# A change to a kernel

A Trainium2 kernel in raw Bass. Each change is traced through the code before it is run; then its result is given, and at the end why.

## The inputs

From the reference program:

~~~python
kernel_name = 'mk_adaln_d1_jaxref_r8_5e3a0b'
~~~

The reference program's inputs, by name, type and shape:

~~~text
L0_attn_x: float32 [4, 1024, 128]
L0_attn_W_q: float32 [128, 128]
L0_attn_W_k: float32 [128, 128]
L0_attn_W_v: float32 [128, 128]
L0_attn_W_o: float32 [128, 128]
L0_ffn_sg: float32 [352, 128]
L0_ffn_su: float32 [352, 128]
L0_ffn_sd: float32 [128, 352]
L0_ffn_rg: float32 [7, 352, 128]
L0_ffn_ru: float32 [7, 352, 128]
L0_ffn_rd: float32 [7, 128, 352]
L0_ffn_wr: float32 [7, 128]
L0_ffn_rb: float32 [7]
L0_c: float32 [4, 128]
L0_wmod: float32 [128, 768]
~~~

## The kernel

This version passes the check below. Parts that the changes do not touch are left out, as marked.

~~~python
from contextlib import ExitStack
import numpy as np
import concourse.bass as bass
from concourse import mybir
F32 = mybir.dt.float32
BF16 = mybir.dt.bfloat16
I32 = mybir.dt.int32
F32R = mybir.dt.float32r
ALU = mybir.AluOpType
ACT = mybir.ActivationFunctionType
AX = mybir.AxisListType
B, S, D = 4, 1024, 128
NH, DK = 16, 8
HQ = 4
NG = NH // HQ
NQ = B * NG
T = 128
TB = S // T
NT = B * TB
CH = 512
NP = 3
RUNS = ((0, NP), (0, 2), (0, 1))
KR = sum(b - a for a, b in RUNS) * DK
HG = 64
KS = HG - NP
HC = HQ // 2
VW = 32
NE, NI = 7, 352
EX = NE + 1
IC = [(0, 128), (128, 128), (256, 96)]
EPS = 1e-5
# ... lines 32 to 37 stand in the diff
GT = NT // GRP
GC = GB * S // CH
NC = GRP * GC
STG = (TOP * GB * S + NE * (T - 1)) // T
ST = GRP * STG
RW = D + 2 * NE
SB = 4
SU = 3 * SB
CST, _at = {}, 0
for _name, _w in (("before", T), ("ones", T), ("steps", GT), ("tiles", STG), ("token", NT), ("pad", RW), ("spare", ST)):
# ... lines 48 to 50 left out
STEPS = [(c, k, max(0, k - CG * c) * T) for c in range(S // CH) for k in range(CG * (c + 1))]
NS = len(STEPS)
HEAD_BANKS = [
    [(0, 0, T, True), (2, 0, 3 * T, True)],
    [(1, 0, 2 * T, True), (5, CH, 2 * T, True)],
    [(3, 0, CH, True)],
    [(4, CH, T, True), (6, CH, 3 * T, True)],
    [(7, CH, CH, True)],
] + [[(q, 0, CH, False)] for q in range(CG, TB)]
assert TB == 2 * CG == 8 and sum(w for bank in HEAD_BANKS for _, _, w, _ in bank) == T * TB * (TB + 1) // 2
# ... lines 61 to 75 stand in the diff
            total += STEP_COST + CH - q0
            slots.append((total, s * SLOTS + j))
    plan, at = [], 0
    for k, (_, group, kind, h, what) in enumerate(near + far):
        slot = next((x for end, x in slots if at < end * whole / total), NS * SLOTS - 1)
        if near and k == len(near) + min(3, len(far)):
            plan.append((slot, "shift", n + 1, None, None))
        plan.append((slot, kind, group, h, what))
        at += piece_cost(kind, what)
    if near and not far:
        plan.append((8 * SLOTS, "shift", n + 1, None, None))
    units = {NQ - 2: range(4), NQ - 1: range(4, 2 * (B - 1))}.get(n, ())
    if units:
        order = [("turn", units[0])]
        for u in units[1:]:
            order += [("turn", u), ("project", u - 1)]
        order.append(("project", units[-1]))
        first = 3 * SLOTS if n == NQ - 2 else 2
        plan += [(first + k * (NS * SLOTS - first - 2) // len(order), kind, n, None, u)
                 for k, (kind, u) in enumerate(order)]
    out = []
    for x in range(NS * SLOTS):
        if x == 3 * SLOTS and n:
            out.append((x, "norm", n - 1, None, 1))
        if x == 7 * SLOTS:
            out.append((x, "norm", n, None, 0))
# ... lines 102 to 124 stand in the diff
    with ctx:
        def sb(name, shape, dt=F32, at=None):
            return (at or ctx).enter_context(nc.sbuf_tensor(name, shape, dt))
        def sem(name):
            return ctx.enter_context(nc.semaphore(name))
# ... lines 130 to 155 left out
        oT = sb("oT", [D, 2, CH])
        wr = sb("wr", [D, NE])
        hT = sb("hT", [D, 2, CH])
        att = ExitStack()
        v_all = sb("v_all", [T, NQ, TB, HQ * DK], at=att)
# ... lines 161 to 168 stand in the diff
        leftmax = [sb(f"leftmax{m}", [T, HQ, TB - CG], at=att) for m in range(3)]
        mparts = [sb(f"mparts{m}", [HQ * TB, NP, T], BF16, at=att) for m in range(3)]
        mrest = sb("mrest", [HQ * TB, T], at=att)
        mneg = sb("mneg", [HQ * TB, T], at=att)
        junk = sb("junk", [T, RING, CH], at=att)
        outT = sb("outT", [128, 2, CH], at=att)
        recip = sb("recip", [T, CG, HQ], at=att)
        pre = ExitStack()
        wq = sb("wq", [D, 2, D], at=pre)
        wk = sb("wk", [D, 2, D], at=pre)
        wv = sb("wv", [D, D], at=pre)
        c_t = sb("c_t", [D, B], at=pre)
        c_s = sb("c_s", [D, B], at=pre)
        c_b = sb("c_b", [D, B, 128], at=pre)
        wmod = sb("wmod", [D, 6, D], at=pre)
# ... lines 184 to 190 stand in the diff
        ws_lo = sb("ws_lo", [D, 2, NI], F32R, at=att)
        w_raw = sb("w_raw", [D, 2, 2, NI], at=att)
        wds = sb("wds", [128, len(IC), D], at=att)
        wds_gated = sb("wds_gated", [128, B, len(IC), D], at=att)
        gtmp = outT
        att.close()
        moe = ctx
        rows = sb("rows", [T, NT, RW], at=moe)
# ... lines 199 to 237 left out
        ps = ctx.enter_context(nc.psum_tensor("ps", [128, 8, CH], F32))
# ... lines 239 to 243 left out
        s_ones = sem("s_ones")
# ... lines 245 to 268 left out
        s_sum = sem("s_sum")
# ... lines 270 to 273 left out
        s_v_free = sem("s_v_free")
        s_parts = sem("s_parts")
        s_spill = [sem(f"s_spill{m}") for m in range(2)]
        s_qk_in = [sem(f"s_qk_in{m}") for m in range(3)]
# ... lines 278 to 283 stand in the diff
        s_mparts = sem("s_mparts")
        s_m_in = [sem(f"s_m_in{m}") for m in range(3)]
        s_scores = sem("s_scores")
        s_exp = sem("s_exp")
# ... lines 288 to 355 left out
            return i + r // 3
        def ring_bank(x):
            return 5 + x % RING
        def ring_written(eng, x):
# ... lines 360 to 366 stand in the diff
                body((n - 1) // 3, (n - 1) % 3 + 1)
        def slot_steps(eng, first, last, body):
            for s in range(first, last + 1):
                body(0, s)
# ... lines 371 to 375 left out
        FIRST_PART = (slice(0, TB), slice(TB, NT))
# ... lines 377 to 382 left out
        def needs(eng, semaphore, value):
            if not (isinstance(value, int) and value <= 0):
                eng.wait_ge(semaphore, value)
        @block.sync
        def _(sp):
            sp.dma_start(c_t[:], c_d).then_inc(s_c, 16)
            xv = x_d.rearrange("(t p) d -> p t d", p=T)
            for b in range(B):
                sp.dma_start(xs[:, b * TB:(b + 1) * TB, :], xv[:, b * TB:(b + 1) * TB, :]).then_inc(s_x[b], 16)
            for dst, src in ((wo[:], wo_d), (tri[:], tri_d), (wr[:], wr_d),
                             (rb[:], rb_d[0:1, :].to_broadcast((128, NE))), (cst[:], cst_d)):
                sp.dma_start(dst, src).then_inc(s_in, 16)
# ... lines 395 to 408 stand in the diff
                k = ks_d[n].rearrange("p (d j g) s -> g (p d) j s", j=HC, g=2)
                for g in range(2):
                    at = g * HG
                    for first, stop in RUNS:
# ... lines 413 to 419 stand in the diff
            def load_shift(i, r):
                m = r % 3
                sp.wait_ge(s_mparts, quad(i, r) + 1)
                for g in range(2):
                    for p in range(NP):
                        row = g * HG + KS + p
                        sp.dma_start(qa[m][row:row + 1, :].rearrange("o (a t) -> o a t", t=T),
                                     mparts[m][g * HC * TB:(g + 1) * HC * TB, p, :]).then_inc(s_m_in[m], 16)
            UNIT = 16 * 2 * NP
            for b in range(B):
                spill(b)
                if b < 2:
                    sp.wait_ge(s_spill[b % 2], UNIT)
                    load_quad(0, b)
            for m in range(2):
                sp.wait_ge(s_spill[m], B // 2 * UNIT)
            load_shift(0, 0)
            sp.dma_start(w_raw[:, 0, 0, :], sw_g_d[0, :, :]).then_inc(s_ws_in, 16)
            sp.dma_start(w_raw[:, 0, 1, :], sw_u_d[0, :, :]).then_inc(s_ws_in, 16)
            for c, (i0, w) in enumerate(IC):
                sp.dma_start(wds[0:w, c, :], sw_d_d[0, i0:i0 + w, :]).then_inc(s_wds, 16)
            def body(i, r):
                n = quad(i, r)
                if not (isinstance(i, int) and n + 2 >= NQ):
                    if not (isinstance(i, int) and n == 0):
                        sp.wait_ge(s_scores, n * (2 * NS))
# ... lines 446 to 448 left out
                if isinstance(i, int) and n == NQ - 2:
                    pad0, _ = CST["pad"]
                    sp.wait_ge(s_in, 16 * 5)
                    sp.dma_start(slot_d.rearrange("(t p) c -> p t c", p=T),
                                 cst[:, pad0:pad0 + RW].unsqueeze(1).to_broadcast((T, ST, RW))).then_inc(s_pad_out, 16)
            quads(sp, body)
            def load_expert(e):
                if e == 0:
                    sp.wait_ge(s_ws_lo, 1)
                elif e >= 2:
                    sp.wait_ge(s_wlo, e - 1)
                sp.dma_start(w_raw[:, e % 2, 0, :], sw_g_d[1 + e, :, :]).then_inc(s_wraw[e % 2], 16)
# ... lines 461 to 467 stand in the diff
                load_expert(e)
            sp.wait_ge(s_scatter[0], 16 * TOP * GT)
            def load_rows(i, r):
                at = tile(i, r, -SB - 1)
                if at:
                    t, j, times = at
                    needs(sp, s_rowT, t - SB + 1)
                    needs(sp, s_meta, t - SB + 1)
                    sp.dma_start(srow[:, j, :], slot_d[bass.ds(t * T, T), :]).then_inc(s_srow[j], 16)
            stop = (ST - SB - 1) // SU
            second = (STG - SB - 1) // SU
# ... lines 479 to 483 left out
            sp.wait_ge(s_scatter[1], 16 * TOP * GT)
# ... lines 485 to 489 left out
            def read_results(g):
                for j in range(SB):
                    sp.wait_ge(s_y_out[j], 16 * ((STG * (g + 1) + SB - 1 - j) // SB))
                for n in range(g * GC, (g + 1) * GC):
                    for k in range(TOP):
                        sp.dma_start(y_in[k][:, n * CG:(n + 1) * CG, :], yv[k, :, n * CG:(n + 1) * CG, :]).then_inc(s_y_in[n], 16)
            def store(g):
                for n in range(g * GC, (g + 1) * GC):
                    sp.wait_ge(s_res, n + 1)
                    sp.dma_start(ov[:, n * CG:(n + 1) * CG, :], xs[:, n * CG:(n + 1) * CG, :]).then_inc(s_out, 16)
# ... lines 500 to 505 left out
            sp.wait_ge(s_out, 16 * NC)
        @block.gpsimd
        def _(pool):
# ... lines 509 to 511 left out
            for m in range(3):
                nc.gpsimd.memset(v4[m][:, :, :, DK:DK + 1], 1.0).then_inc(s_vzero, 1)
            pool.wait_ge(s_vzero, 6)
            def values(i, r):
                m = r % 3
                nc.gpsimd.tensor_copy(v4[m][:, :, :, 0:DK],
                                      v_all[:, bass.ds(quad(i, r), 1), :, :].rearrange("p n k (h d) -> p (n k) h d", h=HQ)
                                      ).then_inc(s_v4, 1)
            for n in range(2 * B):
                b, cols = n // 2, slice(n % 2 * CH, (n % 2 + 1) * CH)
                for w in range(2):
                    pool.wait_ge(s_mid, n * 2 + w + 1)
# ... lines 524 to 529 stand in the diff
                pool.wait_ge(s_raw, 4)
                pool.wait_ge(s_in, 16 * 5)
                for k, g in enumerate((gate_a, gate_b)):
                    row = g[:].rearrange("p b d -> p (b d)")
                    sign, mag = gtmp[:, 0, :], gtmp[:, 1, :]
                    nc.gpsimd.tensor_scalar(sign, row, 0.0, 2.0, ALU.is_ge, ALU.mult).then_inc(s_gsign, 1)
                    pool.wait_ge(s_gsign, 2 * k + 1)
                    nc.gpsimd.tensor_scalar(sign, sign, -1.0, None, ALU.add).then_inc(s_gsign, 1)
                    pool.wait_ge(s_gsign, 2 * k + 2)
                    nc.gpsimd.tensor_tensor(mag, row, sign, ALU.mult).then_inc(s_gmag, 1)
# ... lines 540 to 542 left out
                    nc.gpsimd.tensor_tensor(row, sign, mag, ALU.mult).then_inc(s_gates, 1)
                    pool.wait_ge(s_gates, k + 1)
                nc.gpsimd.tensor_scalar(mod2_rows[:, 1, :, :], mod2_rows[:, 1, :, :], 1.0, None, ALU.add).then_inc(s_gates, 1)
                nc.gpsimd.tensor_tensor(wo_gated[:], wo[:].unsqueeze(1).to_broadcast((D, B, D)), gate_a[:], ALU.mult).then_inc(s_wo, 1)
                pool.wait_ge(s_gates, 3)
            def shared_weights(n):
                if n == 0:
                    pool.wait_ge(s_ws_hi, 1)
                    nc.gpsimd.tensor_tensor(ws_lo[:], w_raw[:, 0, :, :], ws_hi[:].bitcast(F32), ALU.subtract).then_inc(s_ws_lo, 1)
# ... lines 552 to 556 left out
            def shift_parts(n):
                part = [mparts[n % 3][:, p, :] for p in range(NP)]
                pool.wait_ge(s_shift_free, n + 1)
                nc.gpsimd.tensor_tensor(mrest[:], mneg[:], part[0], ALU.subtract).then_inc(s_mrest, 1)
# ... lines 561 to 563 left out
                nc.gpsimd.tensor_tensor(part[2], mrest[:], part[1], ALU.subtract).then_inc(s_mparts, 1)
                pool.wait_ge(s_mparts, n + 1)
            def body(i, r):
# ... lines 567 to 571 left out
                for s, (c, k, q0) in enumerate(STEPS):
# ... lines 573 to 581 left out
                    nc.gpsimd.affine_select(out=p, in_=p, compare_op=ALU.is_ge, fill=0.0, base=0,
                                            pattern=[[0, HQ], [1, T]], channel_multiplier=-1).then_inc(s_mask, 1)
# ... lines 584 to 586 left out
            def scatter(k, t):
                nc.gpsimd.indirect_dma_start(slot_d, bass.IndirectOffsetOnAxis(ap=slot[:, k, t:t + 1], axis=0),
                                             rows[:, t, :], None).then_inc(s_scatter[t // GT], 16)
            def modulate_rows(n):
# ... lines 591 to 597 left out
                nc.gpsimd.tensor_tensor(rows[:, ts, 0:D], rows[:, ts, 0:D],
                                        mod2_rows[:, 0, b:b + 1, :].to_broadcast((T, CG, D)), ALU.add).then_inc(s_rows, 1)
# ... lines 600 to 617 left out
            def slot_step(i, r):
                at = tile(i, r, -2)
                if at:
# ... lines 621 to 626 left out
                    nc.gpsimd.tensor_tensor(s_dest[:, d:d + 1], srow[:, j, bass.ds(D + NE + e, 1)].bitcast(I32),
                                            cst[:, bass.ds(CST["spare"][0] + t, 1)].bitcast(I32), ALU.add).then_inc(s_meta, 1)
# ... lines 629 to 647 left out
            for n in range(GC, NC):
                ts = slice(n * CG, (n + 1) * CG)
                pool.wait_ge(s_y_in[n], 16 * TOP)
                nc.gpsimd.tensor_tensor(y_in[0][:, ts, :], y_in[0][:, ts, :], y_in[1][:, ts, :], ALU.add).then_inc(s_y_sum, 1)
        @block.scalar
        def _(act):
# ... lines 654 to 666 left out
            def normalise1(n):
                act.wait_ge(s_rstd, 1)
                for t in range(n * CG, (n + 1) * CG):
                    last = nc.scalar.activation(xn[:, t, :], xs[:, t, :], ACT.Identity, scale=rstd[:, t:t + 1],
                                                bias=nbias[:, t:t + 1])
                last.then_inc(s_xn, 1)
            def modulate(n):
                b, u = n // 2, n % 2
                act.wait_ge(s_tp, n + 1)
                act.sem_inc(s_seen_act, 1)
                nc.scalar.activation(hT[:, u, :], ps[:, u, :], ACT.Identity, scale=mod1[:, 0, b:b + 1],
                                     bias=mod1[:, 1, b:b + 1]).then_inc(s_hT, 1)
            def project(n):
                b, u, cols = n // 2, n % 2, slice(n % 2 * CH, (n % 2 + 1) * CH)
# ... lines 681 to 689 stand in the diff
                    v_all[:, b * NG:(b + 1) * NG, u * CG:(u + 1) * CG, :].rearrange("p g j e -> p j g e"),
                    ps[:, 6 + u, :].rearrange("p (j g e) -> p j g e", j=CG, g=NG), ACT.Copy).then_inc(s_v_free, 1)
            modulate(0)
            modulate(1)
# ... lines 694 to 701 left out
            for bank, dst in enumerate((gate_a[:], gate_b[:], mod2_rows[:, 0, :, :], mod2_rows[:, 1, :, :])):
                nc.scalar.activation(dst, ps[:, bank, :].rearrange("p (b d) -> p b d", b=B), ACT.Copy).then_inc(s_raw, 1)
            def shift_out(n):
                x = RING_INDEX["shift", n, None, None]
                neg = ps[0:HQ * TB, ring_bank(x), 0:T]
                ring_written(act, x)
                if n:
# ... lines 709 to 714 stand in the diff
                if n:
                    ring_written(act, RING_INDEX["norm", n - 1, None, c])
                nc.scalar.activation(outT[:, c, :], ps[:, 4, :], ACT.Copy).then_inc(s_outT, 1)
            def body(i, r):
                n = quad(i, r)
                first = isinstance(i, int) and n == 0
                for s, (c, k, q0) in enumerate(STEPS):
                    if not (first and s < 4):
                        act.wait_ge(s_pv, n * NS + s - 3)
                    for h in range(2):
# ... lines 725 to 730 stand in the diff
                        copy_out(i, r - 1, 1)
                    if s == 5:
                        copy_out(i, r, 0)
# ... lines 734 to 740 stand in the diff
                act.wait_ge(s_var2, g + 1)
                nc.scalar.activation(rstd[:, ts], rstd[:, ts], ACT.Sqrt).then_inc(s_std2, 1)
            def normalise(n):
                act.wait_ge(s_rstd2, 1 if n * CG < PART[0].stop else 2)
                for t in range(n * CG, (n + 1) * CG):
                    last = nc.scalar.activation(rows[:, t, 0:D], xs[:, t, :], ACT.Identity, scale=rstd[:, t:t + 1],
                                                bias=nbias[:, t:t + 1])
                last.then_inc(s_xn2, 1)
            def modulate2(n):
                b, u = n * CG // TB, n % 2
# ... lines 751 to 756 left out
                nc.scalar.activation(h2_hi[:, n * CH:(n + 1) * CH], ps[:, TURN[u], :], ACT.Identity,
                                     scale=mod2[:, 0, b:b + 1], bias=mod2[:, 1, b:b + 1]).then_inc(s_h2_hi, 1)
            def first_part(e):
                act.wait_ge(s_wraw[e % 2], 32 * (e // 2 + 1))
                nc.scalar.activation(w_hi[:, e, :, :], w_raw[:, e % 2, :, :], ACT.Copy).then_inc(s_whi, 1)
# ... lines 762 to 773 left out
            for u in range(2):
                act.wait_ge(s_ot, u + 1)
                nc.scalar.activation(oT[:, u, :], ps[:, u, :], ACT.Copy).then_inc(s_oT, 1)
# ... lines 777 to 809 left out
            def slot_step(i, r):
                at = tile(i, r, -1)
                if at:
                    t, j, _ = at
# ... lines 814 to 816 left out
                    nc.scalar.activation(h_hi[:, t2, :], ps[:, 0, 0:T], ACT.Copy).then_inc(s_h_hi, 1)
                at = tile(i, r, 0)
                if at:
                    t, j, _ = at
# ... lines 821 to 825 left out
                if at:
# ... lines 827 to 832 left out
                    nc.scalar.activation(y_s[:, j, :], ps[:, 6, 0:D], ACT.Copy, scale=s_weight[:, bass.ds(t, 1)]).then_inc(s_y, 1)
                at = tile(i, r, 1)
                if at:
                    t, j, _ = at
# ... lines 837 to 841 left out
                    nc.scalar.activation(hidT[0:w, t2, 2, :], ps[0:w, 5, 2 * T:3 * T], ACT.Copy).then_inc(s_hidT, 1)
            slot_steps(act, -1, ST + 1, slot_step)
        @block.vector
        def _(dve):
# ... lines 846 to 857 left out
            def variance(ts, done):
# ... lines 859 to 866 left out
                V.scalar_tensor_tensor(rstd[:, ts], part_a[:, ts], 0.25, part_b[:, ts], ALU.mult, ALU.add).then_inc(done, 1)
# ... lines 868 to 897 left out
            V.scalar_tensor_tensor(nbias[:, TB:NT], mean[:, TB:NT], -1.0, rstd[:, TB:NT], ALU.mult, ALU.mult).then_inc(s_rstd, 1)
            dve.wait_ge(s_rope, 32)
            for n in range(2 * B):
                b, u, cols = n // 2, n % 2, slice(n % 2 * CH, (n % 2 + 1) * CH)
                if b >= 2 and u == 0:
                    dve.wait_ge(s_spill[b % 2], 16 * 2 * NP)
                ra = [rot[:, u, w, 0, :] for w in range(2)]
                rb_ = [rot[:, u, w, 1, :] for w in range(2)]
                def products(w):
# ... lines 907 to 909 left out
                    V.tensor_tensor(ra[w], ps[:, 2 + 2 * w, :], cos[:, cols], ALU.mult)
                    V.tensor_tensor(rb_[w], ps[:, 3 + 2 * w, :], sin[:, cols], ALU.mult).then_inc(s_prod, 1)
                def rotated(w):
                    dve.wait_ge(s_prod, n * 2 + w + 3)
                    V.tensor_tensor(ra[w], ra[w], rb_[w], ALU.add).then_inc(s_sum, 1)
                def rest(w):
                    dve.wait_ge(s_hi, n * 2 + w + 1)
                    V.tensor_tensor(rb_[w], ra[w], qk_parts[:, b % 2, w, 0, cols], ALU.subtract).then_inc(s_rest, 1)
                products(0)
# ... lines 919 to 926 stand in the diff
                    last = V.tensor_tensor_reduce(out=junk[:, bank - 5, at:at + w], in0=ps[:, bank, at:at + w],
                                                  in1=tri[:, CH - w:CH], scale=1.0, scalar=LOW, op0=ALU.add, op1=ALU.max,
                                                  accum_out=rowmax[m][:, h, q:q + 1])
                    at += w
                return last
            def full_max(m):
                V.tensor_tensor(rowmax[m][:, :, CG:TB], rowmax[m][:, :, CG:TB], leftmax[m][:], ALU.max).then_inc(s_rowmax, 1)
            dve.wait_ge(s_in, 16 * 5)
# ... lines 935 to 941 stand in the diff
                    row = h % 2 * HC + h // 2
# ... lines 943 to 948 stand in the diff
                    last.then_inc(s_ring_free, 1)
                    if x == LAST_MAX[n]:
                        ring_taken(dve, x)
                        full_max(m)
                elif kind == "turn":
                    V.tensor_copy(oT[:, what % 2, :], ps[:, bank, :]).then_inc(s_ring_free, 1)
                elif kind == "project":
                    xt = xs[:, what * CG:(what + 1) * CG, :]
                    V.tensor_tensor(xt, xt, ps[:, bank, :].rearrange("p (j d) -> p j d", j=CG), ALU.add).then_inc(s_ring_free, 1)
                    ring_taken(dve, x)
                    tile_stats(what * CG, CG)
                elif kind == "norm":
# ... lines 961 to 964 left out
                    V.reciprocal(recip[:], src[:, :, :, DK]).then_inc(s_link, 1)
                    dve.wait_ge(s_link, chain[0] + 1)
                    dst = o_quads[:, c * CG:(c + 1) * CG, n:n + 1, :]
                    V.tensor_tensor(dst.rearrange("p j n (h d) -> p (j n) h d", h=HQ), src[:, :, :, 0:DK],
                                    recip[:].unsqueeze(3).to_broadcast((T, CG, HQ, DK)), ALU.mult).then_inc(s_ring_free, 1)
# ... lines 970 to 980 left out
            for u in range(2):
                n = 2 * b + u
                dve.wait_ge(s_proj, u + 1)
                V.tensor_tensor(xs[:, chunk(n), :], xs[:, chunk(n), :], ps[:, 2 + u, :].rearrange("p (j d) -> p j d", j=CG),
                                ALU.add).then_inc(s_x2, 1)
# ... lines 986 to 988 left out
            def second2(n):
                cols = slice(n * CH, (n + 1) * CH)
                dve.wait_ge(s_h2_hi, n + 1)
                dve.sem_inc(s_seen_dve, 1)
                V.tensor_tensor(h2_lo[:, cols], turned(n), h2_hi[:, cols].bitcast(F32), ALU.subtract).then_inc(s_split2, 1)
            def logits(n):
                dve.wait_ge(s_lg, n + 1)
                V.tensor_tensor(logit[:, chunk(n), :], ps[:, TURN[n % 2], 0:CG * NE].rearrange("p (j e) -> p j e", j=CG),
                                rb[:].unsqueeze(1).to_broadcast((T, CG, NE)), ALU.add).then_inc(s_lg_free, 1)
# ... lines 998 to 1002 left out
            def softmax_shift(g):
# ... lines 1004 to 1006 left out
                V.tensor_tensor(x, x, over(rsum[:], NE), ALU.subtract).then_inc(s_max7, 1)
# ... lines 1008 to 1076 left out
                link(V.tensor_tensor(passed[:], table("tiles", 1).unsqueeze(2).to_broadcast((1, STG, NE)),
                                     end[0:1, :].unsqueeze(1).to_broadcast((1, STG, NE)), ALU.is_ge))
                link(V.reduce_sum(expert_f[:], passed[:], AX.X))
                V.tensor_scalar(expert[:, g * STG:(g + 1) * STG], expert_f[:], float(NE - 1), None, ALU.min).then_inc(s_expert, 1)
            def modulate_rows(n):
# ... lines 1082 to 1086 left out
                V.tensor_tensor(rows[:, ts, 0:D], rows[:, ts, 0:D],
                                mod2_rows[:, 0, b:b + 1, :].to_broadcast((T, CG, D)), ALU.add).then_inc(s_rows_second, 1)
# ... lines 1089 to 1094 left out
            def shared_sum(n):
                dve.wait_ge(s_dn, n + 1)
                V.tensor_tensor(xs[:, chunk(n), :], xs[:, chunk(n), :], ps[:, 4, :].rearrange("p (j d) -> p j d", j=CG),
                                ALU.add).then_inc(s_shared, 1)
            def second_part(e):
                dve.wait_ge(s_whi, e + 1)
                V.tensor_tensor(w_lo[:, e, :, :], w_raw[:, e % 2, :, :], w_hi[:, e, :, :].bitcast(F32),
                                ALU.subtract).then_inc(s_wlo, 1)
# ... lines 1103 to 1178 left out
            def combine(n, part):
# ... lines 1180 to 1186 left out
                else:
                    V.tensor_tensor(xs[:, ts, :], xs[:, ts, :], acc[:, n % 2, :, :], ALU.add).then_inc(s_res, 1)
            first_combine = ST - 3 * GC + 1
            def slot_step(i, r):
                at = tile(i, r, -1)
                if at:
                    t, j, _ = at
                    t2 = j % 2
                    dve.wait_ge(s_h_hi, t + 1)
                    V.tensor_tensor(h_lo[:, t2, :], ps[:, 0, 0:T], h_hi[:, t2, :].bitcast(F32), ALU.subtract).then_inc(s_h_lo, 1)
                at = tile(i, r, 0)
                if at:
                    t, j, _ = at
# ... lines 1200 to 1206 left out
            for n in range(GC, NC):
# ... lines 1208 to 1211 left out
                V.tensor_tensor(xs[:, ts, :], xs[:, ts, :], acc[:, n % 2, :, :], ALU.add).then_inc(s_res, 1)
        @block.tensor
        def _(pe):
            MM = nc.tensor.matmul
# ... lines 1216 to 1231 left out
            for n in range(2 * B):
# ... lines 1233 to 1241 left out
                elif n >= 2:
                    pe.wait_ge(s_v_free, n - 1)
                for j in range(CG):
                    last = MM(ps[:, 6 + u, j * D:(j + 1) * D], hT[:, u, j * T:(j + 1) * T], wv[:], start=True, stop=True)
                last.then_inc(s_v, 1)
                if n + 2 < 2 * B:
                    turn(n + 2)
            pe.wait_ge(s_prod, 2 * 2 * B + 2)
            pe.wait_ge(s_cb, 1)
            for bank, j in enumerate((2, 5, 3, 4)):
# ... lines 1252 to 1274 stand in the diff
                        last = nc.tensor.transpose(ps[:, bank, j * T:(j + 1) * T], o_rows[:, u * CG + j, b, :], eye[:])
                elif kind == "project":
                    b, u = what // 2, what % 2
                    pe.wait_ge(s_wo, 1)
                    ring_taken(pe, RING_INDEX["turn", n, None, what])
                    for j in range(CG):
                        last = MM(ps[:, bank, j * D:(j + 1) * D], oT[:, u, j * T:(j + 1) * T], wo_gated[:, b, :],
                                  start=True, stop=True)
                elif kind == "shift":
                    pe.wait_ge(s_rowmax, n + 1)
                    last = nc.tensor.transpose(ps[0:HQ * TB, bank, 0:T],
                                               rowmax[m][:].rearrange("p h q -> p (h q)"), eye[:])
                else:
                    pe.wait_ge(s_outT, 2 * n + what + 1)
                    for j in range(CG):
                        last = nc.tensor.transpose(ps[:, bank, j * T:(j + 1) * T], outT[:, what, j * T:(j + 1) * T], eye[:])
                last.then_inc(s_ring, 1)
            pe.wait_ge(s_v_free, 2 * B)
            pe.wait_ge(s_ones, 16 * 3 * 2 * 2)
# ... lines 1294 to 1310 left out
            def body(i, r):
                n, m = quad(i, r), r % 3
                first = isinstance(i, int) and n == 0
                pe.wait_ge(s_m_in[m], (third(i, r) + 1) * (16 * 2 * NP))
                todo, group = list(RING_AT[n]), [None]
                def ring_entries(slot):
                    while todo and RING_PIECES[todo[0]][0] <= slot:
                        h = RING_PIECES[todo[0]][3]
                        ring_write(todo.pop(0))
                        group[0] = h % 2 if h is not None else None
                for s, (c, kb, q0) in enumerate(STEPS):
                    for pair in range(HC):
                        if not (first and s == 0):
                            pe.wait_ge(s_exp, n * (2 * NS) + 2 * s + pair - 1)
# ... lines 1325 to 1331 stand in the diff
                        ring_entries(s * SLOTS + pair)
                    if s >= 2:
                        values_product(i, r, s - 2)
                    elif not first:
                        values_product(i, r - 1, NS - 2 + s)
                    ring_entries(s * SLOTS + 2)
            pe.wait_ge(s_raw, 4)
            quads(pe, body)
# ... lines 1340 to 1346 stand in the diff
                    last = nc.tensor.transpose(ps[:, u, j * T:(j + 1) * T],
                                               o_rows[:, u * CG + j, b, :], eye[:])
                last.then_inc(s_ot, 1)
            def turn_normalised(n):
# ... lines 1351 to 1357 stand in the diff
                for j in range(CG):
                    last = nc.tensor.transpose(ps[:, TURN[u], j * T:(j + 1) * T], rows[:, n * CG + j, 0:D], eye[:])
                last.then_inc(s_tp2, 1)
            def router(n):
                pe.wait_ge(s_h2_hi, n + 1)
                for j in range(CG):
                    last = MM(ps[:, TURN[n % 2], j * NE:(j + 1) * NE], turned(n)[:, j * T:(j + 1) * T], wr[:], start=True, stop=True)
                last.then_inc(s_lg, 1)
            def counts(g):
                pe.wait_ge(s_sel, g + 1)
                needs(pe, s_slot, TOP * g)
                for name, at in (("before", 0), ("ones", 1)):
                    c0, w = CST[name]
# ... lines 1371 to 1373 left out
            def gate_up(n, pieces=range(len(IC))):
                cols = slice(n * CH, (n + 1) * CH)
# ... lines 1376 to 1448 left out
            def slot_step(i, r):
# ... lines 1450 to 1457 left out
                if at:
                    t, j, _ = at
# ... lines 1460 to 1469 left out
                if at:
                    t, j, _ = at
# ... lines 1472 to 1480 left out
                if at:
                    t, j, _ = at
# ... lines 1483 to 1489 left out
def kernel(L0_attn_x, L0_attn_W_q, L0_attn_W_k, L0_attn_W_v, L0_attn_W_o, L0_ffn_sg, L0_ffn_su, L0_ffn_sd,
# ... lines 1491 to 1493 left out
    def rows(w, swap):
# ... lines 1495 to 1507 left out
    cst = {"before": np.arange(T)[:, None] < np.arange(T)[None, :], "ones": np.ones((T, T)),
           "steps": np.tile(T * np.arange(GT), (T, 1)), "tiles": np.tile(np.arange(STG), (T, 1)),
           "token": np.arange(T)[:, None] + T * np.arange(NT)[None, :] + ST * T,
           "pad": np.zeros((T, RW)),
           "spare": (np.arange(T)[:, None] + T * np.arange(ST)[None, :]).astype(np.int32).view(np.float32)}
    cst = np.concatenate([cst[name].astype(np.float32) for name in CST], axis=1)
    def experts(shared, routed):
        return np.concatenate([np.asarray(shared)[None], np.asarray(routed)])
    vals = [
        np.asarray(L0_attn_x).reshape(B * S, D), both(L0_attn_W_q), both(L0_attn_W_k),
        np.asarray(L0_attn_W_v).T, np.asarray(L0_attn_W_o).T,
        experts(L0_ffn_sg, L0_ffn_rg).transpose(0, 2, 1), experts(L0_ffn_su, L0_ffn_ru).transpose(0, 2, 1),
# ... lines 1520 to 1526 stand in the diff
    for name, a in zip(_INS, vals):
        a = np.ascontiguousarray(a)
        arrays[f"in_{name}"] = a
        args.append(nc.dram_tensor(f"in_{name}", a.shape, mybir.dt.from_np(a.dtype), kind="ExternalInput").ap())
    out = nc.dram_tensor("out", (B * S, D), F32, kind="ExternalOutput").ap()
    adaln_block(nc, *args, out)
    r = run_bass_kernel_spmd(nc, [arrays], core_ids=[0])
    return r.results[0]["out"].reshape(B, S, D)
~~~

## The check

Each version is built for the chip and then run in the instruction-level simulator with its race detector on. The run must end, and the outputs must be finite and agree with the reference within bounds. A version can fail by a data race, a semaphore race, a deadlock, NaN or inf, wrong values, a read of memory that it has not written, or a refusal by the build. The simulator fills memory that was never written with NaN and refuses most reads of bytes that still belong to an earlier tile.

## Change 1, to the kernel above

~~~diff
--- before.py
+++ after.py
@@ -32,6 +32,8 @@
 SCALE = float(DK) ** -0.5
 LOW = -3.0e38
 CG = CH // T
+DW = CH // 2
+KW = S + DW
 TOP = 2
 GRP = 2
 GB = B // GRP
@@ -61,15 +63,24 @@
 SLOTS = 3
 STEP_COST = 60
 RING = 3
-def head_pieces(j):
-    order = [("masked" if bank[0][3] else "plain", tuple((q, k0, w) for q, k0, w, _ in bank)) for bank in HEAD_BANKS]
-    return [(kind, 2 * j + g, what) for kind, what in order for g in range(2)]
+PAIRED = (7, 6, 5)
+ALL_PAIRED = (7, 6, 5, 4)
+def head_pieces(j, paired):
+    masked = [("masked", 2 * j + g, tuple((q, k0, w) for q, k0, w, _ in bank))
+              for bank in HEAD_BANKS if bank[0][3] for g in range(2)]
+    plain = [("plain", 2 * j + g, ((q, 0, CH),)) for q in range(CG, TB) if q not in paired for g in range(2)]
+    out = []
+    for t, q in enumerate(paired):
+        out += [("diff", 2 * j, q), ("left", 2 * j, q)] + masked[len(masked) * t // len(paired):len(masked) * (t + 1) // len(paired)]
+    return out + plain
 def piece_cost(kind, what):
-    return sum(w + 70 for _, _, w in what)
+    if kind == "diff":
+        return 0
+    return 2 * (DW + 70) if kind == "left" else sum(w + 70 for _, _, w in what)
 def quad_pieces(n):
-    near = [("max", n + 1) + x for x in head_pieces(1)] if n + 1 < NQ else []
-    far = [("max", n + 2) + x for x in head_pieces(0)] if n + 2 < NQ else []
-    whole = sum(piece_cost(k, w) for j in range(HC) for k, _, w in head_pieces(j))
+    near = [("max", n + 1) + x for x in head_pieces(1, PAIRED)] if n + 1 < NQ else []
+    far = [("max", n + 2) + x for x in head_pieces(0, PAIRED)] if n + 2 < NQ else []
+    whole = sum(piece_cost(k, w) for j in range(HC) for k, _, w in head_pieces(j, PAIRED))
     slots, total = [], 0
     for s, (_, _, q0) in enumerate(STEPS):
         for j in range(SLOTS):
@@ -102,23 +113,24 @@
         out += [e for e in plan if e[0] == x]
     return out
 def first_pieces():
-    out = [(None, kind, 0, h, what) for j in range(HC) for kind, h, what in head_pieces(j)]
+    out = [(None, kind, 0, h, what) for j in range(HC) for kind, h, what in head_pieces(j, ALL_PAIRED)]
     out.append((None, "shift", 0, None, None))
-    return out + [(None, kind, 1, h, what) for kind, h, what in head_pieces(0)]
+    return out + [(None, kind, 1, h, what) for kind, h, what in head_pieces(0, ALL_PAIRED)]
 RING_PIECES, RING_AT = [], {}
 for _n, _pieces in [("first", first_pieces())] + [(n, quad_pieces(n)) for n in range(NQ)] + [("last", [(None, "norm", NQ - 1, None, 1)])]:
     RING_AT[_n] = range(len(RING_PIECES), len(RING_PIECES) + len(_pieces))
     RING_PIECES += _pieces
 RING_INDEX = {e[1:]: x for x, e in enumerate(RING_PIECES)}
-SHIFTS = [x for x, e in enumerate(RING_PIECES) if e[1] == "shift"]
-TAKEN = {x: (SHIFTS.index(x) if x in SHIFTS else x - sum(y < x for y in SHIFTS)) for x in range(len(RING_PIECES))}
-SHIFT_STEP = {RING_PIECES[x][2]: RING_PIECES[x][0] // SLOTS for x in SHIFTS if RING_PIECES[x][0] is not None}
+BY_ACT = {kind: [x for x, e in enumerate(RING_PIECES) if e[1] == kind] for kind in ("shift", "diff")}
+BY_DVE = [x for x, e in enumerate(RING_PIECES) if e[1] not in BY_ACT]
+TAKEN = {x: t for which in (BY_DVE, *BY_ACT.values()) for t, x in enumerate(which)}
+SHIFT_STEP = {RING_PIECES[x][2]: RING_PIECES[x][0] // SLOTS for x in BY_ACT["shift"] if RING_PIECES[x][0] is not None}
 LAST_MAX = {n: max(x for x, e in enumerate(RING_PIECES) if e[2] == n and e[3] is not None) for n in range(NQ)}
 FIRST_MAX = {n: min(x for x, e in enumerate(RING_PIECES) if e[2] == n and e[3] is not None) for n in range(NQ)}
 def adaln_block(nc, x_d, wq_d, wk_d, wv_d, wo_d, sw_g_d, sw_u_d, sw_d_d, wr_d, rb_d, c_d, wmod_d,
                 cos_d, sin_d, eye_d, tri_d, cst_d, ones_d, out_d):
     qs_d = nc.dram_tensor("q_parts_scratch", [NQ, NP, DK * HQ, S], BF16, kind="Internal").ap()
-    ks_d = nc.dram_tensor("k_parts_scratch", [NQ, NP, DK * HQ, S], BF16, kind="Internal").ap()
+    ks_d = nc.dram_tensor("k_parts_scratch", [NQ, NP, DK * HQ, KW], BF16, kind="Internal").ap()
     slot_d = nc.dram_tensor("slot_rows_scratch", [ST * T, RW], F32, kind="Internal").ap()
     y_d = nc.dram_tensor("routed_results_scratch", [TOP * B * S + ST * T, D], F32, kind="Internal").ap()
     ctx = ExitStack()
@@ -161,8 +173,10 @@
         qa, ka = [None] * 3, [None] * 3
         for m in (1, 2, 0):
             qa[m] = sb(f"qa{m}", [128, HC * S], BF16, at=att)
-            ka[m] = sb(f"ka{m}", [128, HC * S], BF16, at=att)
-        sb("spare", [T, 12 * CH - T], at=att)
+            ka[m] = sb(f"ka{m}", [128, HC * KW], BF16, at=att)
+        above = sb("above", [T, 2, CH], at=att)
+        kd = sb("kd", [128, 2, 2, DW], at=att)
+        sb("spare", [T, 12 * CH - T - 2 * CH - 4 * DW - 3 * HC * DW // 2], at=att)
         v4 = [sb(f"v4_{m}", [T, TB, HQ, VW], at=att) for m in range(3)]
         tri = sb("tri", [T, CH], at=att)
         rowmax = [sb(f"rowmax{m}", [T, HQ, TB], at=att) for m in range(3)]
@@ -184,7 +198,7 @@
         cos = sb("cos", [128, S], at=pre)
         sin = sb("sin", [128, S], at=pre)
         rot = sb("rot", [128, 2, 2, 2, CH], at=pre)
-        qk_parts = sb("qk_parts", [128, 2, 2, NP, S], BF16, at=pre)
+        qk_parts = sb("qk_parts", [128, 2, 2, NP, KW], BF16, at=pre)
         pre.close()
         probs = [sb(f"probs{m}", [T, HQ, CH], at=att) for m in range(4)]
         ws_hi = sb("ws_hi", [D, 2, NI], F32R, at=att)
@@ -278,6 +292,12 @@
         s_ring = sem("s_ring")
         s_ring_free = sem("s_ring_free")
         s_shift_free = sem("s_shift_free")
+        s_above = sem("s_above")
+        s_kd = sem("s_kd")
+        s_kd_hi = sem("s_kd_hi")
+        s_kd_rest = sem("s_kd_rest")
+        s_kd_mid = sem("s_kd_mid")
+        s_kd_low = sem("s_kd_low")
         s_mrest = sem("s_mrest")
         s_mid_part = sem("s_mid_part")
         s_rowmax = sem("s_rowmax")
@@ -360,7 +380,7 @@
             eng.wait_ge(s_ring, x + 1)
         def ring_taken(eng, x):
             if x >= 0:
-                eng.wait_ge(s_shift_free if x in SHIFTS else s_ring_free, TAKEN[x] + 1)
+                eng.wait_ge({"shift": s_shift_free, "diff": s_above}.get(RING_PIECES[x][1], s_ring_free), TAKEN[x] + 1)
         def quads(eng, body):
             body(0, 0)
             for n in range(1, NQ):
@@ -395,14 +415,16 @@
             for m in range(3):
                 for g in range(2):
                     sp.dma_start(ka[m][g * HG + KR:(g + 1) * HG, :], ones_d.bitcast(BF16)).then_inc(s_ones, 16)
-                    sp.dma_start(qa[m][g * HG + KR:g * HG + KS, :], ones_d[0:KS - KR, :].bitcast(BF16)).then_inc(s_ones, 16)
+                    sp.dma_start(qa[m][g * HG + KR:g * HG + KS, :], ones_d[0:KS - KR, 0:HC * S // 2].bitcast(BF16)).then_inc(s_ones, 16)
             def spill(b):
                 for p, cut in enumerate((s_hi, s_mid, s_parts)):
                     for w, scr in enumerate((qs_d, ks_d)):
                         sp.wait_ge(cut, (b * 2 + 1) * 2 + w + 1)
+                        if w:
+                            sp.wait_ge((s_kd_hi, s_kd_mid, s_kd_low)[p], b + 1)
                         at = NP - 1 - p if w else p
                         dst = scr[b * NG:(b + 1) * NG, at, :, :].rearrange("g r s -> r g s")
-                        sp.dma_start(dst, qk_parts[:, b % 2, w, p, :]).then_inc(s_spill[b % 2], 16)
+                        sp.dma_start(dst, qk_parts[:, b % 2, w, p, 0:KW if w else S]).then_inc(s_spill[b % 2], 16)
             def load_quad(i, r):
                 n, m = quad(i, r), r % 3
                 q = qs_d[n].rearrange("p (d j g) s -> g (p d) j s", j=HC, g=2)
@@ -413,7 +435,7 @@
                         rows_in = (stop - first) * DK
                         q0, k0 = first * DK, (NP - stop) * DK
                         dst_q = qa[m][at:at + rows_in, :].rearrange("r (j s) -> r j s", j=HC)
-                        dst_k = ka[m][at:at + rows_in, :].rearrange("r (j s) -> r j s", j=HC)
+                        dst_k = ka[m][at:at + rows_in, :].rearrange("r (j s) -> r j s", s=KW)
                         sp.dma_start(dst_q, q[g, q0:q0 + rows_in, :, :]).then_inc(s_qk_in[m], 16)
                         sp.dma_start(dst_k, k[g, k0:k0 + rows_in, :, :]).then_inc(s_qk_in[m], 16)
                         at += rows_in
@@ -461,7 +483,7 @@
                 sp.dma_start(w_raw[:, e % 2, 1, :], sw_u_d[1 + e, :, :]).then_inc(s_wraw[e % 2], 16)
             load_expert(0)
             load_expert(1)
-            sp.wait_ge(s_ring_free, len(RING_PIECES) - len(SHIFTS))
+            sp.wait_ge(s_ring_free, len(BY_DVE))
             for c, (i0, w) in enumerate(IC):
                 sp.dma_start(wd[0:w, :, c, :], sw_d_d[1:EX, i0:i0 + w, :].rearrange("e p h -> p e h")).then_inc(s_wd, 16)
             for e in range(2, NE):
@@ -524,6 +546,10 @@
                     pool.sem_inc(s_seen_pool, 1)
                     nc.gpsimd.tensor_tensor(qk_parts[:, b % 2, w, 2, cols], rot[:, n % 2, w, 1, :], qk_parts[:, b % 2, w, 1, cols],
                                             ALU.subtract).then_inc(s_parts, 1)
+                if n % 2 == 0:
+                    pool.wait_ge(s_kd_mid, b + 1)
+                    nc.gpsimd.tensor_tensor(qk_parts[:, b % 2, 1, 2, S:KW], kd[:, b % 2, 1, :], qk_parts[:, b % 2, 1, 1, S:KW],
+                                            ALU.subtract).then_inc(s_kd_low, 1)
             pool.wait_ge(s_v_free, 2 * B)
             values(0, 0)
             def gates():
@@ -681,9 +707,15 @@
                 for w in range(2):
                     act.wait_ge(s_sum, n * 2 + w + 1)
                     nc.scalar.activation(qk_parts[:, b % 2, w, 0, cols], rot[:, u, w, 0, :], ACT.Copy).then_inc(s_hi, 1)
+                if u == 0:
+                    act.wait_ge(s_kd, b + 1)
+                    nc.scalar.activation(qk_parts[:, b % 2, 1, 0, S:KW], kd[:, b % 2, 0, :], ACT.Copy).then_inc(s_kd_hi, 1)
                 for w in range(2):
                     act.wait_ge(s_rest, n * 2 + w + 1)
                     nc.scalar.activation(qk_parts[:, b % 2, w, 1, cols], rot[:, u, w, 1, :], ACT.Copy).then_inc(s_mid, 1)
+                if u == 0:
+                    act.wait_ge(s_kd_rest, b + 1)
+                    nc.scalar.activation(qk_parts[:, b % 2, 1, 1, S:KW], kd[:, b % 2, 1, :], ACT.Copy).then_inc(s_kd_mid, 1)
                 act.wait_ge(s_v, n + 1)
                 act.sem_inc(s_seen_act, 1)
                 nc.scalar.activation(
@@ -709,6 +741,12 @@
                     act.wait_ge(s_mparts, n)
                 nc.scalar.activation(mneg[:], neg, ACT.Copy, scale=-1.0)
                 nc.scalar.activation(mparts[n % 3][:, 0, :], neg, ACT.Copy, scale=-1.0).then_inc(s_shift_free, 1)
+            def keep_above(x):
+                t = TAKEN[x]
+                if t >= 2:
+                    ring_taken(act, BY_ACT["diff"][t - 2] + 1)
+                ring_written(act, x)
+                nc.scalar.activation(above[:, t % 2, :], ps[:, ring_bank(x), :], ACT.Relu).then_inc(s_above, 1)
             def copy_out(i, r, c):
                 n = quad(i, r)
                 act.wait_ge(s_pv, n * NS + CG + c * 2 * CG)
@@ -725,6 +763,9 @@
                         act.wait_ge(s_scores, n * (2 * NS) + 2 * s + h + 1)
                         nc.scalar.activation(probs[s % 4][:, 2 * h:2 * h + 2, 0:CH - q0], ps[:, 2 * h:2 * h + 2, q0:CH],
                                              ACT.Exp, scale=SCALE).then_inc(s_exp, 1)
+                        for x in RING_AT[n]:
+                            if x in BY_ACT["diff"] and s * SLOTS + h == min(RING_PIECES[x][0], s * SLOTS + 1):
+                                keep_above(x)
                     if n + 1 < NQ and s == SHIFT_STEP[n + 1]:
                         shift_out(n + 1)
                     if s == 1 and not first:
@@ -734,7 +775,11 @@
                     if s == 7 and first:
                         act.wait_ge(s_ws_in, 32)
                         nc.scalar.activation(ws_hi[:], w_raw[:, 0, :, :], ACT.Copy).then_inc(s_ws_hi, 1)
-            shift_out(0)
+            for x in RING_AT["first"]:
+                if RING_PIECES[x][1] == "diff":
+                    keep_above(x)
+                elif RING_PIECES[x][1] == "shift":
+                    shift_out(0)
             quads(act, body)
             def deviation(g):
                 ts = PART[g]
@@ -919,8 +964,16 @@
                 products(1)
                 rotated(0)
                 rotated(1)
+                if u == 0:
+                    if b >= 2:
+                        dve.wait_ge(s_kd_low, b - 1)
+                    dve.wait_ge(s_sum, n * 2 + 2)
+                    V.tensor_tensor(kd[:, b % 2, 0, :], ra[1][:, 0:DW], ra[1][:, DW:CH], ALU.subtract).then_inc(s_kd, 1)
                 rest(0)
                 rest(1)
+                if u == 0:
+                    dve.wait_ge(s_kd_hi, b + 1)
+                    V.tensor_tensor(kd[:, b % 2, 1, :], kd[:, b % 2, 0, :], qk_parts[:, b % 2, 1, 0, S:KW], ALU.subtract).then_inc(s_kd_rest, 1)
             def masked_maxima(m, bank, h, parts):
                 at = 0
                 for q, k0, w in parts:
@@ -935,7 +988,7 @@
             def ring_item(x):
                 _, kind, n, h, what = RING_PIECES[x]
                 m, bank = n % 3, ring_bank(x)
-                if kind == "shift":
+                if kind in BY_ACT:
                     return
                 ring_written(dve, x)
                 if h is not None:
@@ -943,6 +996,13 @@
                     dve.sem_inc(s_seen_dve, 1)
                     if kind == "masked":
                         last = masked_maxima(m, bank, row, what)
+                    elif kind == "left":
+                        dve.wait_ge(s_above, TAKEN[x - 1] + 1)
+                        for g in range(2):
+                            cols = slice(g * DW, (g + 1) * DW)
+                            last = V.tensor_tensor_reduce(out=junk[:, bank - 5, cols], in0=ps[:, bank, cols],
+                                                          in1=above[:, TAKEN[x - 1] % 2, cols], scale=1.0, scalar=LOW, op0=ALU.add,
+                                                          op1=ALU.max, accum_out=leftmax[m][:, g * HC + h // 2, what - CG:what - CG + 1])
                     else:
                         q = what[0][0]
                         last = V.reduce_max(leftmax[m][:, row, q - CG:q - CG + 1], ps[:, bank, :], AX.X)
@@ -1252,23 +1312,37 @@
                 for b in range(B):
                     last = MM(ps[:, bank, b * D:(b + 1) * D], c_b[:, b, :], wmod[:, j, :], start=True, stop=True)
             last.then_inc(s_modps, 1)
-            def row_scores(m, bank, kind, h, what):
-                g0, c0 = h % 2 * HG, h // 2 * S
-                parts = what
+            def row_scores(m, bank, h, parts):
+                g0, c0, d0 = h % 2 * HG, h // 2 * S, h // 2 * KW
                 at = 0
                 for q, k0, w in parts:
                     last = MM(ps[:, bank, at:at + w], qa[m][g0:g0 + KS, c0 + q * T:c0 + (q + 1) * T],
-                              ka[m][g0:g0 + KS, c0 + k0:c0 + k0 + w], start=True, stop=True)
+                              ka[m][g0:g0 + KS, d0 + k0:d0 + k0 + w], start=True, stop=True)
                     at += w
                 return last
+            def paired_scores(x, m, j, q):
+                for g, second in ((0, 0), (1, 1), (1, 0), (0, 1)):
+                    k0 = j * KW + (DW if second else S)
+                    last = MM(ps[:, ring_bank(x + second), g * DW:(g + 1) * DW], qa[m][g * HG:g * HG + KS, j * S + q * T:j * S + (q + 1) * T],
+                              ka[m][g * HG:g * HG + KS, k0:k0 + DW], start=True, stop=True)
+                    if g != second:
+                        last.then_inc(s_ring, 1)
             def ring_write(x):
                 _, kind, n, h, what = RING_PIECES[x]
                 m, bank = n % 3, ring_bank(x)
+                if kind == "left":
+                    return
                 ring_taken(pe, x - RING)
+                if kind == "diff":
+                    if x == FIRST_MAX[n]:
+                        pe.wait_ge(s_qk_in[m], (n // 3 + 1) * (2 * 2 * len(RUNS) * 16))
+                    ring_taken(pe, x + 1 - RING)
+                    paired_scores(x, m, h // 2, what)
+                    return
                 if h is not None:
                     if x == FIRST_MAX[n]:
                         pe.wait_ge(s_qk_in[m], (n // 3 + 1) * (2 * 2 * len(RUNS) * 16))
-                    last = row_scores(m, bank, kind, h, what)
+                    last = row_scores(m, bank, h, what)
                 elif kind == "turn":
                     b, u = what // 2, what % 2
                     for j in range(CG):
@@ -1325,7 +1399,7 @@
                         for g in ((1, 0) if group[0] == 0 else (0, 1)):
                             at = pair * S
                             last = MM(ps[:, 2 * pair + g, q0:CH],
-                                      ka[m][g * HG:(g + 1) * HG, at + kb * T:at + (kb + 1) * T],
+                                      ka[m][g * HG:(g + 1) * HG, pair * KW + kb * T:pair * KW + (kb + 1) * T],
                                       qa[m][g * HG:(g + 1) * HG, at + c * CH + q0:at + (c + 1) * CH], start=True, stop=True)
                             group[0] = g
                         last.then_inc(s_scores, 1)
@@ -1340,7 +1414,7 @@
             values_product(5, 0, NS - 2)
             values_product(5, 0, NS - 1)
             ring_write(RING_AT["last"][0])
-            pe.wait_ge(s_ring_free, len(RING_PIECES) - len(SHIFTS))
+            pe.wait_ge(s_ring_free, len(BY_DVE))
             b = B - 1
             for u in range(2):
                 for j in range(CG):
@@ -1351,7 +1425,7 @@
                 u = n % 2
                 pe.wait_ge(s_xn2, n + 1)
                 if n < 2:
-                    pe.wait_ge(s_ring_free, len(RING_PIECES) - len(SHIFTS))
+                    pe.wait_ge(s_ring_free, len(BY_DVE))
                 else:
                     pe.wait_ge(s_h2_hi, n - 1)
                     pe.wait_ge(s_lg_free, n - 1)
@@ -1520,7 +1594,7 @@
         experts(L0_ffn_sd, L0_ffn_rd).transpose(0, 2, 1), np.asarray(L0_ffn_wr).T,
         np.asarray(L0_ffn_rb).reshape(1, NE), np.asarray(L0_c).T, np.asarray(L0_wmod),
         cos.astype(np.float32), sin.astype(np.float32), np.eye(128, dtype=np.float32), tri, cst,
-        np.repeat(np.array([0] * (KS - KR) + [0x3F803F80] * NP, np.uint32)[:, None], HC * S // 2, axis=1).view(np.float32),
+        np.repeat(np.array([0] * (KS - KR) + [0x3F803F80] * NP, np.uint32)[:, None], HC * KW // 2, axis=1).view(np.float32),
     ]
     nc = bacc.Bacc("TRN2", target_bir_lowering=False, num_devices=1)
     arrays, args = {}, []
~~~

### Trace

1. Hunks in order.
- Constants: DW = 256, KW = 1280.
- Piece lists: new kinds "diff" and "left"; PAIRED (7, 6, 5) and ALL_PAIRED; diff costs 0, left costs 2 * 326 = 652.
- `first_pieces` uses ALL_PAIRED; BY_ACT, BY_DVE, TAKEN and SHIFT_STEP are rebuilt; ks_d is widened to KW.
- SBUF: ka widened, `above` and `kd` added, `spare` reduced, `qk_parts` widened to KW.
- Six semaphores: s_above, s_kd, s_kd_hi, s_kd_rest, s_kd_mid, s_kd_low.
- `ring_taken` picks one of three semaphores.
- sync: ones load, spill and load_quad use KW; the final ring wait is `len(BY_DVE)`.
- gpsimd: third part of kd. scalar: first and second parts, `keep_above`, calls in the prologue and in `body`.
- vector: kd difference and rest, "left" reduction.
- tensor: `row_scores` with d0, `paired_scores`, `ring_write`, score matmuls with KW, ring waits. Host: ones widened.

2. Does space still fit beside the new tiles? In fp32 words per partition, ka adds 3*HC*DW/2 = 768, above adds 1024 and kd adds 4*256 = 1024. The spare loses exactly `2 * CH + 4 * DW + 3 * HC * DW // 2` = 2816, leaving 3200. qk_parts adds 2*2*3*256*2 = 6144 bytes in the `pre` region. The full total needs omitted lines, so it cannot be formed.

3. Is the difference column block complete before it is read? For b = 0, vector waits `s_sum, n * 2 + 2` and writes kd[0] with s_kd = 1. Scalar waits s_kd 1 and writes part 0 with s_kd_hi = 1. Vector waits s_kd_hi 1 and writes kd[1] with s_kd_rest = 1. Scalar writes part 1 with s_kd_mid = 1, and gpsimd writes part 2 with s_kd_low = 1. Spill waits `(s_kd_hi, s_kd_mid, s_kd_low)[p], b + 1` for w = 1. At b = 2, kd is reused after `s_kd_low, b - 1` = 1, whose producer follows both earlier readers. qk_parts is reused after s_spill 96, which still counts six DMAs. This chain holds.

4. Shapes: ka is viewed as "r (j s)" with s=KW, two blocks of 1280, and `k[g, ...]` supplies j by 1280. The qa ones take `0:HC * S // 2` fp32 words, hence 2048 bf16. Host rows have HC*KW/2 = 1280 words, which is 2560 bf16 for ka. All agree.

5. Does the pairing compute the right maximum? Bank x gets q·(kL−kR) from columns S:KW, and bank x+1 gets q·kR from DW:CH. Relu of the first plus the second is max(qkL, qkR). The destination row `g * HC + h // 2` equals the old row formula. `tensor_tensor_reduce` has one PSUM input and one SBUF input, within the Trainium skill's PSUM limit for VectorE.

6. Could two row tiles hit one bank at once? The Trainium skill's PSUM page warns of exactly this. The order is (0,0) bank x, (1,1) bank x+1, (1,0) bank x, (0,1) bank x+1. (1,0) must follow (1,1) on the same row group, by which time the equally long (0,0), started earlier, has streamed. (0,1) starts after (1,0) starts, hence after (1,1). s_ring rises after (1,0), when both halves of bank x have been issued, and again after (0,1). MATMULs complete in program order, so these increments are good.

7. Can something fall between a diff and its left? Diff costs 0, so `at` is unchanged and both get the same slot. Norms are placed before the plan entries of a slot, and the shift goes before far[3], a masked piece. The pair is adjacent, so `TAKEN[x - 1]` names the diff. PE waits for x-3 and x-2 before writing. `above` is rewritten only after left t-2. The first-phase scalar loop visits diffs and the shift in ring order, one call each.

8. In `body`, on which step is each diff evacuated? The condition is `s * SLOTS + h == min(RING_PIECES[x][0], s * SLOTS + 1)`. The apparent intent is that slots 3s, 3s+1 and 3s+2 belong to step s. The question is what happens for a piece of a much later slot. With slot 10 and s = 0, h = 1, the left side is 1 and min(10, 1) = 1. That is true. Nothing in the condition bounds the slot by 3s+2.

9. Actual slots for n = 0. Per-slot costs in steps 0 to 3 are 572, 444, 316, 188; over 12 steps the total is 15984. A pair of heads costs lefts 1956 + masked 6240 + plain 1164 = 9360, so whole = 18720 and the ratio is 1.171.
- Near diff 0: at = 0, slot 0.
- Near diff 1: at = 652 + 3*652 = 2608, scaled 2227. Slot ends are 1716, 2160, 2604, so slot 4.
- Near diff 2: at = 2608 + 652 + 652 + 582 + 582 = 5076, scaled 4334. Slot 9 ends at 4184 and slot 10 at 4372, so slot 10.
- The three far diffs come later still.

10. Scalar, n = 0, s = 0. After the exp for h = 0, diff 0 matches (0 == 0). After the exp for h = 1, s_exp stands at 2 at most. The loop then finds diff 1 (1 == min(4, 1)) and calls `keep_above`, then diff 2 (1 == min(10, 1)) and calls it too. Each call executes `ring_written(act, x)`, a wait on s_ring for x + 1.

11. How far can PE go with s_exp = 2? Its wait is `s_exp, n * (2 * NS) + 2 * s + pair - 1`. At s = 1, pair 0 needs 1 and pair 1 needs 2, so slots 3, 4 and 5 are reachable and diff 1 at slot 4 can be written. At s = 2, pair 0 needs 3. Diff 2 is written only by `ring_entries` at s = 3, pair 1, later in PE's stream. The third exp is s = 1, h = 0, later in scalar's stream, behind the wait for diff 2. Scalar waits for PE and PE waits for scalar.

12. Can another engine break that cycle? s_ring is incremented in the printed code only by PE's `ring_write` and `paired_scores`, and s_exp only by scalar's exp. Vector merely consumes the ring. RING_AT[0] is a static range and `body(0, 0)` runs with plain integers, so no runtime condition skips the calls. Even without the hang, diff 2 would be evacuated again at s = 1 and s = 2, and s_above would run ahead.

13. Remaining places: `len(BY_DVE)` matches the s_ring_free count, one increment per non-ACT piece. FIRST_MAX of each quad is a diff and has its s_qk_in wait in the new branch. The group switch after a pair is 0, matching the last matmul (0,1).

14. Weighing: the projection and first-phase maxima appear sound. The first quad's body contains a cycle certain on every schedule, met in its opening steps, between scalar's `ring_written` for the slot-10 diff and PE's wait for s_exp 3. The unformed space total is a lesser risk. The forecast is a hang.

Verdict before the run: it deadlocks (chance of passing: 4 in 100).

### Result

The version failed with a data race.

~~~text
PsumBankConflict: PSUM bank conflict (core 0): PE WRITE(ps) and the earlier PE WRITE(ps) both use PSUM bank 5, partitions 0-31, and nothing orders them: the earlier instruction is PE instruction #117 and engine PE is only synchronized with PE instructions through #100. PSUM collision: two Tensor Engine matmuls from different row tiles (stationary operands at SBUF partitions 0 and 64, tiling mode 64x128) write the same PSUM bank quadrant (partitions 0-127 and 0-127) without ordering. The PE array runs different row tiles of one tiling mode concurrently; on trn2 this is NRT error 1004 (PSUM_COLLISION) at 4 or more fp32 columns per matmul and silently wrong sums at 1-2 columns.
Prior Instruction I-10715 :  PE Matmult wait:S[s_qk_in0]>=192 out=[dt.float32@ps_set+2560:[[4096, 128], [1, 256]]] in=[dt.bfloat16@ka0_set+1024:[[2560, 61], [1, 256]], dt.bfloat16@qa0_set+896:[[2048, 61], [1, 128]]] start_tensor_calc=True stop_tensor_calc=True tile_size=(64, 128) tile_position=(0, 0) 
Current Instruction I-10717 :  PE Matmult out=[dt.float32@ps_set+2816:[[4096, 128], [1, 256]]] in=[dt.bfloat16@ka0_set+164864:[[2560, 61], [1, 256]], dt.bfloat16@qa0_set+131968:[[2048, 61], [1, 128]]] start_tensor_calc=True stop_tensor_calc=True tile_size=(64, 128) tile_position=(64, 0)  update:S[s_ring]++1
~~~

## Trying a fix

The prior instruction writes ps from offset 2560, bank 5, from row tile 0; the current one writes from 2816, the same bank, from row tile 64. They are the first and third passes of `paired_scores`, (0, 0) and (1, 0), added by the loop line `((0, 0), (1, 1), (1, 0), (0, 1))`. Step 6 took queue order and equal lengths for ordering, but row tiles run concurrently. Passes (1, 1) and (0, 1) repeat the slip in bank x + 1. One wait after (1, 1), on that matmul's own increment, covers both banks because matmuls complete in program order. Swapping passes cannot help: each bank receives both row tiles. Steps 8 to 12 found a second fault, hidden behind this one: the `min` in scalar's `body` admits diffs of later steps. It is bounded to the piece's own step.

~~~diff
--- before.py
+++ after.py
@@ -294,4 +294,5 @@
         s_shift_free = sem("s_shift_free")
         s_above = sem("s_above")
+        s_pair = sem("s_pair")
         s_kd = sem("s_kd")
         s_kd_hi = sem("s_kd_hi")
@@ -765,5 +766,5 @@
                                              ACT.Exp, scale=SCALE).then_inc(s_exp, 1)
                         for x in RING_AT[n]:
-                            if x in BY_ACT["diff"] and s * SLOTS + h == min(RING_PIECES[x][0], s * SLOTS + 1):
+                            if x in BY_ACT["diff"] and s == RING_PIECES[x][0] // SLOTS and h == min(RING_PIECES[x][0] % SLOTS, 1):
                                 keep_above(x)
                     if n + 1 < NQ and s == SHIFT_STEP[n + 1]:
@@ -1328,4 +1329,7 @@
                     if g != second:
                         last.then_inc(s_ring, 1)
+                    elif second:
+                        last.then_inc(s_pair, 1)
+                        pe.wait_ge(s_pair, TAKEN[x] + 1)
             def ring_write(x):
                 _, kind, n, h, what = RING_PIECES[x]
~~~

Each pair raises s_pair once, and diffs are written in TAKEN order, so the count is exact and PE waits only on work already issued. Each diff is now evacuated once, in its own step. The shift at slot 19 belongs to step 6 and the next far diff at slot 21 to step 7, so `shift_out` comes first. One more semaphore and faults in left-out lines remain as risks; a pass is likely. Chance of passing: 82 in 100.

The patched version passed the check.

The patched version passes, which bears out the wait in `paired_scores` as a cure. The fault of steps 8 to 12 was mended in the same try, so neither hunk was tested alone, and the hang itself was never seen. The patched version was not run on a chip. It keeps the whole pairing and holds the last two passes until the first two have completed.

## Why change 1 failed

The deciding rule is in the message and in the Trainium skill's PSUM page: different row tiles may not access one bank at the same time, and software must synchronize them. Before the change, each maxima piece had one head h, so `row_scores` filled its bank from one row tile, and `ring_taken(pe, x - RING)` parted it from the bank's next piece.

Chip harm is unclear. The collision is documented, but (1, 1) sits between the pair on the second row group and may separate them in time. Nothing guarantees that; not run.

The trace in hindsight. Step 6 named the exact pair and closed it wrongly. "by which time the equally long (0,0), started earlier, has streamed" turned a timing estimate into an order. "(0,1) starts after (1,0) starts, hence after (1,1)" makes the same slip for bank x + 1: the order of the starts does not show that (1, 1) has completed. In-order matmul completion licenses one increment on the last matmul; the rule still requires synchronization between row tiles on one bank. The patched version uses both: the increment on (1, 1) stands for (0, 0) as well, and PE waits for it before (1, 0).

Step 14 was also wrong that the first-phase maxima "appear sound", and so its forecast named the wrong failure. The first-phase ring pieces come before any quad body, so this race precedes anything in `body`.

Steps 8 to 12 hold on recount: 15984, 18720, and slots 0, 4 and 10. The failing run stopped short of their cycle. The patched version does not have it: its condition ties s to `RING_PIECES[x][0] // SLOTS`.

To carry over. When matmuls of one tiling mode from different row tiles, here with stationary operands that start at partitions 0 and 64, are newly sent to one quadrant of a PSUM bank, look for a wait or an explicit drain between them that covers the completion of the earlier one; disjoint columns, an intervening matmul on another bank or in-order completion do not replace it.
